# A change to a kernel

A Trainium2 kernel in raw Bass. Each change is traced through the code before it is run; then its result is given, and at the end why.

## The inputs

The reference program's inputs, by name, type and shape:

~~~text
dense_ctx: float32 [1024, 16]
ids: int32 [1024, 32]
tbl_0: float32 [1250, 64]
tbl_1: float32 [12500, 64]
tbl_2: float32 [12500, 64]
tbl_3: float32 [1250, 64]
tbl_4: float32 [125000, 64]
tbl_5: float32 [1250, 64]
tbl_6: float32 [1000, 64]
tbl_7: float32 [12500, 64]
tbl_8: float32 [12500, 64]
tbl_9: float32 [1250, 64]
tbl_10: float32 [12500, 64]
tbl_11: float32 [1250, 64]
tbl_12: float32 [125000, 64]
tbl_13: float32 [125000, 64]
tbl_14: float32 [1000, 64]
tbl_15: float32 [1000, 64]
tbl_16: float32 [12500, 64]
tbl_17: float32 [1000, 64]
tbl_18: float32 [12500, 64]
tbl_19: float32 [1000, 64]
tbl_20: float32 [12500, 64]
tbl_21: float32 [1000, 64]
tbl_22: float32 [1250, 64]
tbl_23: float32 [1000, 64]
tbl_24: float32 [1250, 64]
tbl_25: float32 [1250, 64]
tbl_26: float32 [1000, 64]
tbl_27: float32 [1000, 64]
tbl_28: float32 [1250, 64]
tbl_29: float32 [1000, 64]
tbl_30: float32 [1000, 64]
tbl_31: float32 [1000, 64]
W_top1: float32 [512, 512]
b_top1: float32 [512]
W_top2: float32 [512, 256]
b_top2: float32 [256]
W_top3: float32 [256, 1]
L0_rec_kernel: float32 [64, 496, 64]
~~~

## The kernel

This version passes the check below.

~~~python
import numpy as np
import concourse.bass as bass
from concourse import mybir
from contextlib import ExitStack
BATCH, FIELDS, EMBED, DENSE = 1024, 32, 64, 16
PAIRS = FIELDS * (FIELDS - 1) // 2
HID1, HID2 = 512, 256
P = 128
TILES = FIELDS // 2
SIZE = 256
BLOCKS = BATCH // SIZE
SUBS = SIZE // P
K_ORDER = []
for tile in range(TILES):
    K_ORDER += [((tile, s), (tile, s + 1)) for s in range(0, tile - 1, 2)]
    if tile % 4 == 3:
        K_ORDER.append(((tile - 2, tile - 3), (tile, tile - 1)))
    if tile % 8 == 7:
        K_ORDER.append((tile, None))
NK = len(K_ORDER)
IN_PASSES = [((tile, 0), (tile, 1)) for tile in range(2, TILES)]
DOUBLES = [double for double in K_ORDER if double not in IN_PASSES]
ND = len(DOUBLES)
QUADS = ND // 2
SLOTS = 16
ZGROUPS, ZROWS = 2, 4
NP = len(IN_PASSES) // 2 * SUBS
SUMS = 16
assert NK == 62 and ND == 48 and QUADS == 24 and NP == 14 and len(IN_PASSES) * 8 + DENSE == P
def k_of(d):
    return K_ORDER.index(DOUBLES[d])
def self_tile(tile, bank, half, side):
    return tile - 7 + 4 * side + 2 * bank + (1 - half)
def z_row(d, bank, half, side):
    q, first = divmod(d, 2)
    column_tile = 32 * (2 * first + bank)
    return (side, column_tile + 2 * q + half) if q < SLOTS else (2, column_tile + 16 * side + 2 * (q - SLOTS) + half)
def pass_row(tile, bank, field):
    return 8 * (tile - 2) + 4 * bank + field
def tile_of(d):
    return DOUBLES[d][0] if DOUBLES[d][1] is None else DOUBLES[d][1][0]
def pass_of(j):
    return 2 + 2 * (j // SUBS), j % SUBS
URING, PRING, CRING, RING, LANES = 3, 8, 3, 8, 8
BURST = 4
def quads_behind(n):
    return range(max(0, n // 2 - 3), n // 2 - 1) if n % BURST == BURST - 1 else range(0)
LOOKED_UP = BLOCKS * TILES
def lane_count(m):
    return 32 * SUBS * (m // LANES + 1)
K_FIRST = [min(d for d, double in enumerate(K_ORDER) if (double[1] or double)[0] == tile) for tile in range(2, TILES)] + [NK]
K_AFTER_TILE = [max(0, tile - 3) for tile in range(2, TILES)]
START, TILE_TIME, LANDING = 3.0, 5.0, 2.4
DOUBLE, QUAD, CHANGE, TURN, TRANSPOSE, FILL = 0.86, 0.87, 0.34, 0.2, 0.12, 0.23
class Plan:
    def __init__(self):
        self.order, self.before, self.behind, self.quads, self.sums, self.folded = [], [], [], [], [], []
        self.fill = [0] * LOOKED_UP
        self.now, self.issued, self.there, self.done = 2.5, START, [], []
        self.open, self.passes, self.folds, self.last_fold = [], 0, 0, 0
        for n in range(BLOCKS * ND):
            self.add_double(n)
        while self.open:
            self.add_sums(SUMS, 0)
    def landed(self, m):
        while len(self.there) <= m:
            n = len(self.there)
            self.issued = max(self.issued, self.done[n - RING] if n >= RING else 0) + TILE_TIME
            self.there.append(self.issued + LANDING)
        return self.there[m]
    def count(self):
        m = len(self.done)
        return 2 if m >= TILES and m % 2 == 0 else 1
    def transpose(self, into, count):
        into.append((len(self.done), count))
        self.now += TURN + TRANSPOSE * SUBS * count
        self.done += [self.now] * count
    def append(self, what, before):
        self.order.append(what)
        self.before.append(before)
        self.behind.append([])
        self.quads.append(range(0))
        self.sums.append([])
        self.folded.append(None)
        self.now += DOUBLE
    def add_double(self, n):
        b, d = divmod(n, ND)
        here, needed = [], b * TILES + tile_of(d)
        while len(self.done) <= needed:
            m, count = len(self.done), self.count()
            there = self.landed(m + count - 1)
            if there > self.now:
                self.fill[m] = int(0.8 * (there - self.now) / FILL)
                self.now = there
            self.transpose(here, count)
            self.now += 0.6 if len(self.done) > needed else 0
        self.append((b, d, None), here)
        self.add_sums(6, 2)
        if n % BURST == BURST - 1:
            self.add_pass()
            if len(self.open) < 2:
                self.add_pass()
            if len(self.done) < LOOKED_UP and self.landed(len(self.done) + self.count() - 1) + 1 <= self.now - 2.4:
                self.transpose(self.behind[-1], self.count())
            self.quads[-1] = quads_behind(n)
            self.now += QUAD * len(self.quads[-1]) + CHANGE
            summed = self.passes - len(self.open)
            if summed >= (self.folds + 1) * NP and len(self.order) > self.last_fold + 3:
                self.folded[-1] = self.folds
                self.folds += 1
    def add_pass(self):
        b, j = divmod(self.passes, NP)
        if b < BLOCKS and len(self.open) < CRING and len(self.done) > b * TILES + pass_of(j)[0] + 1:
            self.append((b, None, j), [])
            self.open.append([len(self.order) - 1, b, j, 0])
            self.passes += 1
            self.add_sums(6, 2)
    def add_sums(self, count, distance):
        while count > 0 and self.open and self.open[0][0] <= len(self.order) - 1 - distance:
            n, b, j, first = self.open[0]
            end = min(SUMS, first + count)
            count -= end - first
            self.sums[-1].append((b, j, first, end))
            self.open[0][3] = end
            if end == SUMS:
                self.open.pop(0)
                self.last_fold = len(self.order)
PLAN = Plan()
AT = {what: n for n, what in enumerate(PLAN.order)}
PIECES = len(PLAN.order)
assert PIECES == len(AT) == BLOCKS * (ND + NP)
def tower(nc, ids, tables, kern, dense, w1, b1, w2, b2, w3, out):
    f32, u32 = mybir.dt.float32, mybir.dt.uint32
    ALU, ACT = mybir.AluOpType, mybir.ActivationFunctionType
    with ExitStack() as ctx:
        def sb(name, shape, dt=f32):
            return ctx.enter_context(nc.sbuf_tensor(name, shape, dt))
        def pb(name, shape):
            return ctx.enter_context(nc.psum_tensor(name, shape, f32))
        def sem(name):
            return ctx.enter_context(nc.semaphore(name))
        k_sb = sb("k_sb", [P, NK, 2, P])
        rows = sb("rows", [P, TILES, BATCH])
        nat = sb("nat", [P, RING, SUBS, P])
        nat01 = sb("nat01", [P, 2, SUBS, 2, P])
        prod = sb("prod", [P, PRING, 2, 2, SIZE])
        pass_prod = sb("pass_prod", [P, CRING, 2, 2, SIZE])
        z_nat = sb("z_nat", [P, 2, SUBS, P])
        zT = sb("zT", [P, ZROWS, BATCH])
        by_self = sb("by_self", [P, 2, 2, SIZE])
        w3_sb = sb("w3_sb", [P, HID2 // P])
        b1_sb = sb("b1_sb", [P, HID1 // P])
        b2_sb = sb("b2_sb", [P, HID2 // P])
        y_sb = sb("y_sb", [P, BATCH // 4])
        ids_sb = sb("ids_sb", [P, BATCH // P * FIELDS], u32)
        ident = sb("ident", [P, P])
        sel = sb("sel", [P, 62])
        w1_sb, w2_sb = rows[:, :, 0:P], rows[:, 0:HID1 * HID2 // P // P, P:2 * P]
        k_flat = k_sb.rearrange("p d s n -> p (d s n)")
        def h1T(g, cols):
            return k_flat[:, g * BATCH + cols.start:g * BATCH + cols.stop]
        def h2T(g, cols):
            return k_flat[:, (4 + g) * BATCH + cols.start:(4 + g) * BATCH + cols.stop]
        u_ps = pb("u_ps", [P, URING, 2, 2, SIZE])
        t_ps = pb("t_ps", [P, 2, SUBS, P])
        z_ps = pb("z_ps", [P, 2, SIZE])
        u_flat = u_ps.rearrange("p r h s n -> p (r h) (s n)")
        def h_ps(n):
            return u_flat[:, n % 6, :]
        ids_in, ident_zero, ident_ready = sem("ids_in"), sem("ident_zero"), sem("ident_ready")
        sel_zero, sel_ready = sem("sel_zero"), sem("sel_ready")
        gathered = [sem(f"gathered{s}") for s in range(LANES)]
        transposed, rows_ready, by_self_ready = sem("transposed"), sem("rows_ready"), sem("by_self_ready")
        k_in = [sem(f"k_in{n}") for n in range(TILES)]
        u_ready, prod_ready, summed, z_out = sem("u_ready"), sem("prod_ready"), sem("summed"), sem("z_out")
        z_zero, pass_summed, z_transposed, zT_out = sem("z_zero"), sem("pass_summed"), sem("z_transposed"), sem("zT_out")
        dense_in = [sem(f"dense_in{b}") for b in range(BLOCKS)]
        w1_in, w2_in, small_in = sem("w1_in"), sem("w2_in"), sem("small_in")
        h1_ps_ready, h1_ready, h2_ps_ready, h2_ready = sem("h1_ps_ready"), sem("h1_ready"), sem("h2_ps_ready"), sem("h2_ready")
        y_ps_ready, y_ready, stored = sem("y_ps_ready"), sem("y_ready"), sem("stored")
        def nat_of(m, s):
            b, tile = divmod(m, TILES)
            return nat01[:, b % 2, s, tile, :] if tile < 2 else nat[:, m % RING, s, :]
        def cols_of(b):
            return slice(b * SIZE, (b + 1) * SIZE)
        block_done = [max(AT[b, ND - 1, None], AT[b, None, NP - 1]) + 1 for b in range(BLOCKS)]
        block = ctx.enter_context(nc.Block())
        @block.gpsimd
        def _(pool):
            nc.gpsimd.memset(ident[:], 0.0).then_inc(ident_zero, 1)
            pool.wait_ge(ident_zero, 1)
            nc.gpsimd.affine_select(out=ident[:], in_=ident[:], compare_op=ALU.not_equal, fill=1.0, base=0,
                                    pattern=[[-1, P]], channel_multiplier=1).then_inc(ident_ready, 1)
            pool.wait_ge(ids_in, 16)
            for m in range(LOOKED_UP):
                b, tile = divmod(m, TILES)
                if m >= LANES:
                    pool.wait_ge(transposed, m - LANES + 1)
                if tile == 0 and b >= 2:
                    pool.wait_ge(prod_ready, AT[b - 2, None, NP - 1] + 1)
                for n in range(SUBS):
                    for h in range(2):
                        f = 2 * tile + h
                        col = (b * SUBS + n) * FIELDS + f
                        pool.indirect_dma_start(
                            nat_of(m, n)[:, h * EMBED:(h + 1) * EMBED], None, tables[f],
                            bass.IndirectOffsetOnAxis(ids_sb[:, col:col + 1], 0)).then_inc(gathered[m % LANES], 16)
            for m in range(LOOKED_UP - LANES, LOOKED_UP):
                pool.wait_ge(gathered[m % LANES], lane_count(m))
        @block.sync
        def _(sp):
            sp.dma_start(ids_sb[:], ids).then_inc(ids_in, 16)
            for n, (a, z) in enumerate(zip(K_FIRST, K_FIRST[1:])):
                if K_AFTER_TILE[n]:
                    sp.wait_ge(transposed, K_AFTER_TILE[n])
                sp.dma_start(k_sb[:, a:z], kern[:, a:z]).then_inc(k_in[n + 2], 16)
            sp.dma_start(w3_sb[:], w3).then_inc(small_in, 16)
            sp.dma_start(b1_sb[:], b1).then_inc(small_in, 16)
            sp.dma_start(b2_sb[:], b2).then_inc(small_in, 16)
            sp.wait_ge(z_zero, 1)
            for b in range(2):
                sp.dma_start(z_nat[:, b % 2, :, P - DENSE:P], dense[:, b * SUBS:(b + 1) * SUBS, :]).then_inc(dense_in[b], 16)
            sp.wait_ge(prod_ready, block_done[0])
            sp.dma_start(w1_sb, w1).then_inc(w1_in, 16)
            sp.dma_start(w2_sb, w2).then_inc(w2_in, 16)
            for b in range(2, BLOCKS):
                sp.wait_ge(z_transposed, b - 1)
                sp.dma_start(z_nat[:, b % 2, :, P - DENSE:P], dense[:, b * SUBS:(b + 1) * SUBS, :]).then_inc(dense_in[b], 16)
            sp.wait_ge(y_ready, 4)
            sp.dma_start(out.rearrange("o (k n) -> (o k) n", k=4), y_sb[0:P:32, :]).then_inc(stored, 16)
            sp.wait_ge(stored, 16)
        @block.scalar
        def _(act):
            def rows_out(m, count):
                b, tile = divmod(m, TILES)
                act.wait_ge(transposed, m + count)
                nc.scalar.activation(rows[:, tile:tile + count, cols_of(b)],
                                     t_ps[:, 0:count].rearrange("p t n c -> p t (n c)"), ACT.Copy).then_inc(rows_ready, count)
            def gather_by_self(b, d):
                tile = DOUBLES[d][0]
                act.wait_ge(rows_ready, b * TILES + tile + 1)
                earlier = [n for n, (c, e, _) in enumerate(PLAN.order) if n < AT[b, d, None] and e is not None and DOUBLES[e][1] is None]
                if earlier:
                    act.wait_ge(prod_ready, earlier[-1] + 1)
                flat = by_self.rearrange("p s b n -> p (s b) n")
                for half in range(2):
                    part, t = slice(EMBED * half, EMBED * (half + 1)), self_tile(tile, 0, half, 0)
                    nc.scalar.activation(flat[part], rows[part, t:t + 7:2, cols_of(b)], ACT.Copy).then_inc(by_self_ready, 1)
            def add_along(b, j, first, end):
                tile, s = pass_of(j)
                if first == 0:
                    act.wait_ge(prod_ready, AT[b, None, j] + 1)
                for x in range(first, end):
                    bank, t, field = x // 8, x // 4 % 2, x % 4
                    row = pass_row(tile + t, bank, field)
                    of = pass_prod[:, (b * NP + j) % CRING, bank, t, field * EMBED:(field + 1) * EMBED]
                    op = nc.scalar.activation(of, of, ACT.Copy, accum_out=z_nat[:, b % 2, s, row:row + 1])
                if end == SUMS:
                    op.then_inc(pass_summed, 1)
            def z_evacuate(b, g):
                act.wait_ge(summed, b * QUADS + min(QUADS, (g + 1) * SLOTS))
                if g == 0:
                    nc.scalar.activation(zT[:, 0:2, cols_of(b)], z_ps[:], ACT.Copy).then_inc(z_out, 1)
                else:
                    nc.scalar.activation(zT[:, 2, cols_of(b)], z_ps[:, 0, :], ACT.Copy).then_inc(z_out, 1)
            def zT_evacuate(b):
                act.wait_ge(z_transposed, b + 1)
                nc.scalar.activation(zT[:, ZROWS - 1, cols_of(b)], t_ps[:, 0].rearrange("p n c -> p (n c)"), ACT.Copy).then_inc(zT_out, 1)
            act.wait_ge(z_zero, 1)
            for n, (b, d, j) in enumerate(PLAN.order):
                for m, count in PLAN.before[n]:
                    rows_out(m, count)
                if d is not None and d + 3 < ND and DOUBLES[d + 3][1] is None:
                    gather_by_self(b, d + 3)
                for which in PLAN.sums[n]:
                    add_along(*which)
                for m, count in PLAN.behind[n]:
                    rows_out(m, count)
                for q in PLAN.quads[n]:
                    if q % QUADS in (SLOTS - 1, QUADS - 1):
                        z_evacuate(q // QUADS, q % QUADS // SLOTS)
                if PLAN.folded[n] is not None:
                    zT_evacuate(PLAN.folded[n])
            z_evacuate(BLOCKS - 1, ZGROUPS - 1)
            act.wait_ge(small_in, 48)
            def h1_out(n):
                m, cols = n % 4, slice(n // 4 * 512, (n // 4 + 1) * 512)
                act.wait_ge(h1_ps_ready, n + 1)
                nc.scalar.activation(h1T(m, cols), h_ps(n), ACT.Relu, bias=b1_sb[:, m:m + 1]).then_inc(h1_ready, 1)
            for n in range(8):
                h1_out(n)
            for n in range(4):
                m, cols = n % 2, slice(n // 2 * 512, (n // 2 + 1) * 512)
                act.wait_ge(h2_ps_ready, n + 1)
                nc.scalar.activation(h2T(m, cols), h_ps(8 + n), ACT.Relu, bias=b2_sb[:, m:m + 1]).then_inc(h2_ready, 1)
            act.wait_ge(y_ps_ready, 1)
            for k in (0, 2):
                nc.scalar.activation(y_sb[32 * k:32 * k + 1, :], h_ps(12)[32 * k:32 * k + 1, 0:(BATCH // 4)], ACT.Copy).then_inc(y_ready, 1)
        @block.vector
        def _(dve):
            nc.vector.memset(sel[:], 0.0).then_inc(sel_zero, 1)
            nc.vector.memset(z_nat[:], 0.0).then_inc(z_zero, 1)
            dve.wait_ge(sel_zero, 1)
            nc.vector.memset(sel[0:EMBED, 30:31], 1.0).then_inc(sel_ready, 1)
            nc.vector.memset(sel[EMBED:P, 31:32], 1.0).then_inc(sel_ready, 1)
            def multiply_double(n, b, d):
                u, a = u_ps[:, n % URING], b * ND + d
                to = prod[:, a % PRING]
                dve.wait_ge(u_ready, n + 1)
                if a >= PRING:
                    dve.wait_ge(summed, (a - PRING) // 2 + 1)
                one, two = DOUBLES[d]
                if two is not None:
                    by = rows[:, one[1]:two[1] + 1:two[1] - one[1], cols_of(b)]
                    nc.vector.tensor_tensor(to, u, by.unsqueeze(1).to_broadcast([P, 2, 2, SIZE]), ALU.mult).then_inc(prod_ready, 1)
                else:
                    dve.wait_ge(by_self_ready, 2 * sum(e is not None and DOUBLES[e][1] is None for _, e, _ in PLAN.order[:n + 1]))
                    nc.vector.tensor_tensor(to, u, by_self.rearrange("p s b n -> p b s n"), ALU.mult).then_inc(prod_ready, 1)
            def multiply_pass(n, b, j):
                u, k = u_ps[:, n % URING], b * NP + j
                dve.wait_ge(u_ready, n + 1)
                if k >= CRING:
                    dve.wait_ge(pass_summed, k - CRING + 1)
                by = nat01[:, b % 2, pass_of(j)[1]].rearrange("p t n -> p (t n)").unsqueeze(1).unsqueeze(1)
                nc.vector.tensor_tensor(pass_prod[:, k % CRING], u, by.to_broadcast([P, 2, 2, SIZE]), ALU.mult).then_inc(prod_ready, 1)
            for n, (b, d, j) in enumerate(PLAN.order):
                if d is not None:
                    multiply_double(n, b, d)
                else:
                    multiply_pass(n, b, j)
            dve.wait_ge(y_ps_ready, 1)
            for k in (1, 3):
                nc.vector.tensor_copy(y_sb[32 * k:32 * k + 1, :], h_ps(12)[32 * k:32 * k + 1, 0:(BATCH // 4)]).then_inc(y_ready, 1)
        @block.tensor
        def _(pe):
            def fill(n, count):
                if count and n >= URING:
                    pe.wait_ge(prod_ready, n - URING + 1)
                for _ in range(count):
                    nc.tensor.matmul(u_ps[:, n % URING, 0, 0, 0:P], ident[:], ident[:], start=True, stop=True)
            def transpose(m, count, folds):
                for t in range(m, m + count):
                    pe.wait_ge(gathered[t % LANES], lane_count(t))
                if m > 0:
                    pe.wait_ge(rows_ready, m)
                if folds:
                    pe.wait_ge(zT_out, folds)
                for t in range(count):
                    for s in range(SUBS):
                        op = nc.tensor.transpose(t_ps[:, t, s, :], nat_of(m + t, s), ident[:])
                op.then_inc(transposed, count)
            def fold(b, tiles):
                pe.wait_ge(pass_summed, (b + 1) * NP)
                pe.wait_ge(dense_in[b], 16)
                pe.wait_ge(rows_ready, tiles)
                if b > 0:
                    pe.wait_ge(zT_out, b)
                for s in range(SUBS):
                    op = nc.tensor.transpose(t_ps[:, 0, s, :], z_nat[:, b % 2, s, :], ident[:])
                op.then_inc(z_transposed, 1)
            def interact(n, b, d):
                if n >= URING:
                    pe.wait_ge(prod_ready, n - URING + 1)
                pe.wait_ge(rows_ready, b * TILES + tile_of(d) + 1)
                for side in range(2):
                    u = u_ps[:, n % URING, :, side, :]
                    if DOUBLES[d][1] is not None:
                        tile = DOUBLES[d][side][0]
                        for h in range(2):
                            part = slice(EMBED * h, EMBED * (h + 1))
                            op = nc.tensor.matmul(u[:, h, :], k_sb[part, k_of(d), side, :], rows[part, tile, cols_of(b)], start=True, stop=True)
                    else:
                        for turn in range(2):
                            for h in range(2):
                                bank, half = turn ^ h, 1 - h
                                tile = self_tile(DOUBLES[d][0], bank, half, side)
                                part, into = slice(EMBED * h, EMBED * (h + 1)), slice(EMBED * half, EMBED * (half + 1))
                                op = nc.tensor.matmul(u[into, bank, :], k_sb[part, k_of(d), side, EMBED * turn:EMBED * (turn + 1)],
                                                      rows[part, tile, cols_of(b)], start=True, stop=True)
                op.then_inc(u_ready, 1)
            def interact_pass(n, b, j):
                first, s = pass_of(j)
                at = b * SIZE + s * P
                if n >= URING:
                    pe.wait_ge(prod_ready, n - URING + 1)
                pe.wait_ge(rows_ready, b * TILES + first + 2)
                for t in range(2):
                    k = K_ORDER.index(((first + t, 0), (first + t, 1)))
                    for h in range(2):
                        part = slice(EMBED * h, EMBED * (h + 1))
                        op = nc.tensor.matmul(u_ps[:, n % URING, h, t, :], rows[part, first + t, at:at + P],
                                              k_sb[part, k].rearrange("p s n -> p (s n)"), start=True, stop=True)
                op.then_inc(u_ready, 1)
            def add_up(quad):
                b, q = divmod(quad, QUADS)
                g, slot = divmod(q, SLOTS)
                if slot == 0 and (b, g) != (0, 0):
                    pe.wait_ge(z_out, b * ZGROUPS + g)
                pe.wait_ge(prod_ready, AT[b, 2 * q + 1, None] + 1)
                a, last = 2 * quad, slot == SLOTS - 1 or q == QUADS - 1
                if g == 0:
                    for k in range(4):
                        op = nc.tensor.matmul(z_ps[32 * k:32 * k + 32, :, :], sel[:, 30 - 2 * slot:62 - 2 * slot],
                                              prod[:, (a + k // 2) % PRING, k % 2], start=slot == 0, stop=last)
                else:
                    for side in range(2):
                        row = 16 * side + 2 * slot
                        for k in range(4):
                            op = nc.tensor.matmul(z_ps[32 * k:32 * k + 32, 0, :], sel[:, 30 - row:62 - row],
                                                  prod[:, (a + k // 2) % PRING, k % 2, side], start=slot == side == 0, stop=last and side == 1)
                op.then_inc(summed, 1)
            pe.wait_ge(ident_ready, 1)
            pe.wait_ge(sel_ready, 2)
            k_here, tiles, folds = 1, 0, 0
            for n, (b, d, j) in enumerate(PLAN.order):
                for m, count in PLAN.before[n]:
                    fill(n, PLAN.fill[m])
                    transpose(m, count, folds)
                    tiles += count
                needed = tile_of(d) if d is not None else pass_of(j)[0] + 1
                while k_here < needed:
                    k_here += 1
                    pe.wait_ge(k_in[k_here], 16)
                if d is not None:
                    interact(n, b, d)
                else:
                    interact_pass(n, b, j)
                for m, count in PLAN.behind[n]:
                    transpose(m, count, folds)
                    tiles += count
                for quad in PLAN.quads[n]:
                    add_up(quad)
                if PLAN.folded[n] is not None:
                    fold(PLAN.folded[n], tiles)
                    folds += 1
            for quad in range(BLOCKS * QUADS - BURST // 2, BLOCKS * QUADS):
                add_up(quad)
            def h1_product(n):
                m, cols = n % 4, slice(n // 4 * 512, (n // 4 + 1) * 512)
                for r in range(ZROWS):
                    op = nc.tensor.matmul(h_ps(n), w1_sb[:, r * (HID1 // P) + m, :], zT[:, r, cols], start=r == 0, stop=r == ZROWS - 1)
                op.then_inc(h1_ps_ready, 1)
            pe.wait_ge(w1_in, 16)
            pe.wait_ge(z_out, (BLOCKS - 2) * ZGROUPS)
            pe.wait_ge(zT_out, BLOCKS - 2)
            pe.wait_ge(prod_ready, PIECES)
            for n in range(4):
                h1_product(n)
            pe.wait_ge(z_out, BLOCKS * ZGROUPS)
            pe.wait_ge(zT_out, BLOCKS)
            for n in range(4, 8):
                if n >= 6:
                    pe.wait_ge(h1_ready, n - 5)
                h1_product(n)
            pe.wait_ge(w2_in, 16)
            for n in range(4):
                m, cols = n % 2, slice(n // 2 * 512, (n // 2 + 1) * 512)
                pe.wait_ge(h1_ready, max(4 * (n // 2 + 1), n + 3))
                for g in range(HID1 // P):
                    op = nc.tensor.matmul(h_ps(8 + n), w2_sb[:, g * (HID2 // P) + m, :], h1T(g, cols), start=g == 0, stop=g == HID1 // P - 1)
                op.then_inc(h2_ps_ready, 1)
            pe.wait_ge(small_in, 48)
            pe.wait_ge(h2_ready, 4)
            for g in range(HID2 // P):
                for k in range(4):
                    op = nc.tensor.matmul(h_ps(12)[32 * k:32 * k + 1, 0:(BATCH // 4)], w3_sb[:, g:g + 1], h2T(g, slice(k * (BATCH // 4), (k + 1) * (BATCH // 4))),
                                          start=g == 0, stop=g == HID2 // P - 1)
            op.then_inc(y_ps_ready, 1)
def kernel(**inputs):
    import concourse.bacc as bacc
    from concourse.bass_utils import run_bass_kernel_spmd
    nc = bacc.Bacc("TRN2", target_bir_lowering=False, num_devices=1)
    arrays = {}
    def dram(name, a):
        a = np.ascontiguousarray(a)
        arrays[name] = a
        return nc.dram_tensor(name, a.shape, mybir.dt.from_np(a.dtype), kind="ExternalInput").ap()
    k_in = np.asarray(inputs["L0_rec_kernel"])
    w1_in = np.asarray(inputs["W_top1"])
    first = [r * (2 * FIELDS - r - 1) // 2 - r - 1 for r in range(FIELDS)]
    k_rows = np.zeros((2, EMBED, NK, 2, 2, EMBED), k_in.dtype)
    w1_rows = np.zeros((ZROWS, P, HID1), w1_in.dtype)
    for k, double in enumerate(K_ORDER):
        for side in range(2):
            for bank in range(2):
                for half in range(2):
                    if double[1] is not None:
                        tile, s = double[side]
                        pair = first[2 * s + half] + 2 * tile + bank
                        k_rows[bank, :, k, side, half] = k_in[:, pair]
                    else:
                        t = self_tile(double[0], bank, half, side)
                        pair = first[2 * t] + 2 * t + 1
                        k_rows[1 - half, :, k, side, bank ^ 1 - half] = k_in[:, pair].T if half else k_in[:, pair]
                    if double in DOUBLES:
                        w1_rows[z_row(DOUBLES.index(double), bank, half, side)] = w1_in[pair]
                    else:
                        w1_rows[ZROWS - 1, pass_row(tile, bank, 2 * s + half)] = w1_in[pair]
    w1_rows[ZROWS - 1, P - DENSE:P] = w1_in[PAIRS:]
    ids = np.asarray(inputs["ids"]).reshape(BATCH // P, P, FIELDS).transpose(1, 0, 2).reshape(P, -1).view(np.uint32)
    args = [dram("ids", ids), [dram(f"tbl_{f}", np.asarray(inputs[f"tbl_{f}"])) for f in range(FIELDS)],
            dram("kern", k_rows.reshape(P, NK, 2, P)), dram("dense", np.asarray(inputs["dense_ctx"]).reshape(BATCH // P, P, DENSE).transpose(1, 0, 2)),
            dram("w1", w1_rows.transpose(1, 0, 2).reshape(P, -1, P)), dram("b1", np.asarray(inputs["b_top1"]).reshape(-1, P).T),
            dram("w2", np.asarray(inputs["W_top2"]).reshape(-1, P, HID2).transpose(1, 0, 2).reshape(P, -1, P)),
            dram("b2", np.asarray(inputs["b_top2"]).reshape(-1, P).T),
            dram("w3", np.asarray(inputs["W_top3"]).reshape(-1, P).T)]
    out = nc.dram_tensor("out", (1, BATCH), mybir.dt.float32, kind="ExternalOutput").ap()
    tower(nc, *args, out)
    r = run_bass_kernel_spmd(nc, [arrays], core_ids=[0])
    return r.results[0]["out"].reshape(BATCH, 1)
~~~

## The check

Each version is built for the chip and then run in the instruction-level simulator with its race detector on. The run must end, and the outputs must be finite and agree with the reference within bounds. A version can fail by a data race, a semaphore race, a deadlock, NaN or inf, wrong values, a read of memory that it has not written, or a refusal by the build. The simulator fills memory that was never written with NaN and refuses most reads of bytes that still belong to an earlier tile.

## Change 1, to the kernel above

~~~diff
--- before.py
+++ after.py
@@ -30,7 +30,7 @@
 def k_of(d):
     return K_ORDER.index(DOUBLES[d])
 def self_tile(tile, bank, half, side):
-    return tile - 7 + 4 * side + 2 * bank + (1 - half)
+    return tile - 7 + 4 * side + 2 * bank + half
 def z_row(d, bank, half, side):
     q, first = divmod(d, 2)
     column_tile = 32 * (2 * first + bank)
@@ -50,71 +50,94 @@
     return 32 * SUBS * (m // LANES + 1)
 K_FIRST = [min(d for d, double in enumerate(K_ORDER) if (double[1] or double)[0] == tile) for tile in range(2, TILES)] + [NK]
 K_AFTER_TILE = [max(0, tile - 3) for tile in range(2, TILES)]
-START, TILE_TIME, LANDING = 3.0, 5.0, 2.4
-DOUBLE, QUAD, CHANGE, TURN, TRANSPOSE, FILL = 0.86, 0.87, 0.34, 0.2, 0.12, 0.23
+START, GATHER, LANDING = 3.2, 1.25, 2.35
+PIECE, QUAD, TURN, TRANSPOSE, COPY, FOLD, FILL = 0.87, 0.87, 0.17, 0.33, 0.55, 0.5, 0.23
 class Plan:
     def __init__(self):
         self.order, self.before, self.behind, self.quads, self.sums, self.folded = [], [], [], [], [], []
         self.fill = [0] * LOOKED_UP
-        self.now, self.issued, self.there, self.done = 2.5, START, [], []
-        self.open, self.passes, self.folds, self.last_fold = [], 0, 0, 0
-        for n in range(BLOCKS * ND):
-            self.add_double(n)
+        self.now, self.copied, self.issued, self.there, self.done, self.here = 2.0, 0, START, [], [], []
+        self.open, self.passes, self.folds, self.last_fold, self.doubles = [], 0, 0, 0, 0
+        while self.doubles < BLOCKS * ND:
+            self.step()
         while self.open:
             self.add_sums(SUMS, 0)
     def landed(self, m):
         while len(self.there) <= m:
             n = len(self.there)
-            self.issued = max(self.issued, self.done[n - RING] if n >= RING else 0) + TILE_TIME
-            self.there.append(self.issued + LANDING)
+            self.issued = max(self.issued, self.done[n - RING] if n >= RING else 0) + 2 * SUBS * GATHER
+            self.there.append(self.issued - GATHER + LANDING)
         return self.there[m]
     def count(self):
         m = len(self.done)
         return 2 if m >= TILES and m % 2 == 0 else 1
-    def transpose(self, into, count):
-        into.append((len(self.done), count))
-        self.now += TURN + TRANSPOSE * SUBS * count
+    def next_there(self):
+        return self.landed(len(self.done) + self.count() - 1)
+    def left(self):
+        n = self.doubles
+        while n < BLOCKS * ND and n // ND * TILES + tile_of(n % ND) < len(self.done):
+            n += 1
+        return n - self.doubles
+    def pass_there(self):
+        b, j = divmod(self.passes, NP)
+        return b < BLOCKS and len(self.open) < CRING and len(self.done) > b * TILES + pass_of(j)[0] + 1
+    def transpose(self, into):
+        m, count = len(self.done), self.count()
+        if self.next_there() > self.now:
+            self.fill[m] = int(0.8 * (self.next_there() - self.now) / FILL)
+            self.now = self.next_there()
+        into.append((m, count))
+        self.now += TURN + TRANSPOSE * count
         self.done += [self.now] * count
-    def append(self, what, before):
+        self.copied = self.now + COPY
+    def step(self):
+        left, more = self.left(), len(self.done) < LOOKED_UP
+        if more and (left == 0 or left == 1 and len(self.done) < TILES):
+            if self.next_there() > self.now and self.pass_there():
+                self.add_pass()
+                return
+            self.transpose(self.here)
+            if left == 0:
+                if self.left() and self.pass_there():
+                    self.add_pass()
+                if len(self.done) < TILES or not self.left():
+                    return
+        self.add_double()
+    def append(self, what):
         self.order.append(what)
-        self.before.append(before)
+        self.before.append(self.here)
+        self.here = []
         self.behind.append([])
         self.quads.append(range(0))
         self.sums.append([])
         self.folded.append(None)
-        self.now += DOUBLE
-    def add_double(self, n):
+        self.now += PIECE
+        self.add_sums(6 if len(self.open) == CRING or self.doubles >= (BLOCKS - 1) * ND else 4, 2)
+    def add_double(self):
+        n = self.doubles
         b, d = divmod(n, ND)
-        here, needed = [], b * TILES + tile_of(d)
-        while len(self.done) <= needed:
-            m, count = len(self.done), self.count()
-            there = self.landed(m + count - 1)
-            if there > self.now:
-                self.fill[m] = int(0.8 * (there - self.now) / FILL)
-                self.now = there
-            self.transpose(here, count)
-            self.now += 0.6 if len(self.done) > needed else 0
-        self.append((b, d, None), here)
-        self.add_sums(6, 2)
+        if self.left() and b * TILES + tile_of(d) == len(self.done) - 1:
+            self.now = max(self.now, self.copied)
+        self.append((b, d, None))
+        self.doubles += 1
         if n % BURST == BURST - 1:
-            self.add_pass()
-            if len(self.open) < 2:
+            if self.pass_there():
                 self.add_pass()
-            if len(self.done) < LOOKED_UP and self.landed(len(self.done) + self.count() - 1) + 1 <= self.now - 2.4:
-                self.transpose(self.behind[-1], self.count())
+            if self.pass_there() and len(self.open) < 2:
+                self.add_pass()
+            if len(self.done) < LOOKED_UP and self.next_there() <= self.now - 1.5:
+                self.transpose(self.behind[-1])
             self.quads[-1] = quads_behind(n)
-            self.now += QUAD * len(self.quads[-1]) + CHANGE
-            summed = self.passes - len(self.open)
-            if summed >= (self.folds + 1) * NP and len(self.order) > self.last_fold + 3:
+            self.now += QUAD * len(self.quads[-1]) + 2 * TURN
+            if self.passes - len(self.open) >= (self.folds + 1) * NP and len(self.order) > self.last_fold + 3:
                 self.folded[-1] = self.folds
                 self.folds += 1
+                self.now += FOLD
     def add_pass(self):
         b, j = divmod(self.passes, NP)
-        if b < BLOCKS and len(self.open) < CRING and len(self.done) > b * TILES + pass_of(j)[0] + 1:
-            self.append((b, None, j), [])
-            self.open.append([len(self.order) - 1, b, j, 0])
-            self.passes += 1
-            self.add_sums(6, 2)
+        self.append((b, None, j))
+        self.open.append([len(self.order) - 1, b, j, 0])
+        self.passes += 1
     def add_sums(self, count, distance):
         while count > 0 and self.open and self.open[0][0] <= len(self.order) - 1 - distance:
             n, b, j, first = self.open[0]
@@ -128,7 +151,8 @@
 PLAN = Plan()
 AT = {what: n for n, what in enumerate(PLAN.order)}
 PIECES = len(PLAN.order)
-assert PIECES == len(AT) == BLOCKS * (ND + NP)
+SELFS = [(b, d) for b, d, _ in PLAN.order if d is not None and DOUBLES[d][1] is None]
+assert PIECES == len(AT) == BLOCKS * (ND + NP) and PLAN.folds == BLOCKS
 def tower(nc, ids, tables, kern, dense, w1, b1, w2, b2, w3, out):
     f32, u32 = mybir.dt.float32, mybir.dt.uint32
     ALU, ACT = mybir.AluOpType, mybir.ActivationFunctionType
@@ -170,7 +194,7 @@
         ids_in, ident_zero, ident_ready = sem("ids_in"), sem("ident_zero"), sem("ident_ready")
         sel_zero, sel_ready = sem("sel_zero"), sem("sel_ready")
         gathered = [sem(f"gathered{s}") for s in range(LANES)]
-        transposed, rows_ready, by_self_ready = sem("transposed"), sem("rows_ready"), sem("by_self_ready")
+        transposed, rows_ready, by_self_in = sem("transposed"), sem("rows_ready"), sem("by_self_in")
         k_in = [sem(f"k_in{n}") for n in range(TILES)]
         u_ready, prod_ready, summed, z_out = sem("u_ready"), sem("prod_ready"), sem("summed"), sem("z_out")
         z_zero, pass_summed, z_transposed, zT_out = sem("z_zero"), sem("pass_summed"), sem("z_transposed"), sem("zT_out")
@@ -210,23 +234,42 @@
         @block.sync
         def _(sp):
             sp.dma_start(ids_sb[:], ids).then_inc(ids_in, 16)
-            for n, (a, z) in enumerate(zip(K_FIRST, K_FIRST[1:])):
+            def by_self_load(n):
+                b, d = SELFS[n]
+                tile = DOUBLES[d][0]
+                sp.wait_ge(rows_ready, b * TILES + tile + 1)
+                if n > 0:
+                    sp.wait_ge(prod_ready, AT[SELFS[n - 1] + (None,)] + 1)
+                for bank in range(2):
+                    for half in range(2):
+                        t = self_tile(tile, bank, half, 0)
+                        sp.dma_start(by_self[EMBED * half:EMBED * (half + 1), :, bank, :],
+                                     rows[EMBED * (1 - bank):EMBED * (2 - bank), t:t + 5:4, cols_of(b)]).then_inc(by_self_in, 16)
+            def dense_load(b):
+                sp.dma_start(z_nat[:, b % 2, :, P - DENSE:P], dense[:, b * SUBS:(b + 1) * SUBS, :]).then_inc(dense_in[b], 16)
+            for n, (first, end) in enumerate(zip(K_FIRST, K_FIRST[1:])):
+                if K_AFTER_TILE[n] == 8:
+                    by_self_load(0)
                 if K_AFTER_TILE[n]:
                     sp.wait_ge(transposed, K_AFTER_TILE[n])
-                sp.dma_start(k_sb[:, a:z], kern[:, a:z]).then_inc(k_in[n + 2], 16)
+                sp.dma_start(k_sb[:, first:end], kern[:, first:end]).then_inc(k_in[n + 2], 16)
             sp.dma_start(w3_sb[:], w3).then_inc(small_in, 16)
             sp.dma_start(b1_sb[:], b1).then_inc(small_in, 16)
             sp.dma_start(b2_sb[:], b2).then_inc(small_in, 16)
             sp.wait_ge(z_zero, 1)
-            for b in range(2):
-                sp.dma_start(z_nat[:, b % 2, :, P - DENSE:P], dense[:, b * SUBS:(b + 1) * SUBS, :]).then_inc(dense_in[b], 16)
+            dense_load(0)
+            dense_load(1)
+            by_self_load(1)
             sp.wait_ge(prod_ready, block_done[0])
             sp.dma_start(w1_sb, w1).then_inc(w1_in, 16)
             sp.dma_start(w2_sb, w2).then_inc(w2_in, 16)
-            for b in range(2, BLOCKS):
-                sp.wait_ge(z_transposed, b - 1)
-                sp.dma_start(z_nat[:, b % 2, :, P - DENSE:P], dense[:, b * SUBS:(b + 1) * SUBS, :]).then_inc(dense_in[b], 16)
-            sp.wait_ge(y_ready, 4)
+            for b in range(1, BLOCKS):
+                by_self_load(2 * b)
+                if b + 1 < BLOCKS:
+                    sp.wait_ge(z_transposed, b)
+                    dense_load(b + 1)
+                by_self_load(2 * b + 1)
+            sp.wait_ge(y_ready, 1)
             sp.dma_start(out.rearrange("o (k n) -> (o k) n", k=4), y_sb[0:P:32, :]).then_inc(stored, 16)
             sp.wait_ge(stored, 16)
         @block.scalar
@@ -236,16 +279,6 @@
                 act.wait_ge(transposed, m + count)
                 nc.scalar.activation(rows[:, tile:tile + count, cols_of(b)],
                                      t_ps[:, 0:count].rearrange("p t n c -> p t (n c)"), ACT.Copy).then_inc(rows_ready, count)
-            def gather_by_self(b, d):
-                tile = DOUBLES[d][0]
-                act.wait_ge(rows_ready, b * TILES + tile + 1)
-                earlier = [n for n, (c, e, _) in enumerate(PLAN.order) if n < AT[b, d, None] and e is not None and DOUBLES[e][1] is None]
-                if earlier:
-                    act.wait_ge(prod_ready, earlier[-1] + 1)
-                flat = by_self.rearrange("p s b n -> p (s b) n")
-                for half in range(2):
-                    part, t = slice(EMBED * half, EMBED * (half + 1)), self_tile(tile, 0, half, 0)
-                    nc.scalar.activation(flat[part], rows[part, t:t + 7:2, cols_of(b)], ACT.Copy).then_inc(by_self_ready, 1)
             def add_along(b, j, first, end):
                 tile, s = pass_of(j)
                 if first == 0:
@@ -270,8 +303,6 @@
             for n, (b, d, j) in enumerate(PLAN.order):
                 for m, count in PLAN.before[n]:
                     rows_out(m, count)
-                if d is not None and d + 3 < ND and DOUBLES[d + 3][1] is None:
-                    gather_by_self(b, d + 3)
                 for which in PLAN.sums[n]:
                     add_along(*which)
                 for m, count in PLAN.behind[n]:
@@ -294,8 +325,7 @@
                 act.wait_ge(h2_ps_ready, n + 1)
                 nc.scalar.activation(h2T(m, cols), h_ps(8 + n), ACT.Relu, bias=b2_sb[:, m:m + 1]).then_inc(h2_ready, 1)
             act.wait_ge(y_ps_ready, 1)
-            for k in (0, 2):
-                nc.scalar.activation(y_sb[32 * k:32 * k + 1, :], h_ps(12)[32 * k:32 * k + 1, 0:(BATCH // 4)], ACT.Copy).then_inc(y_ready, 1)
+            nc.scalar.activation(y_sb[0:97, :], h_ps(12)[0:97, 0:(BATCH // 4)], ACT.Copy).then_inc(y_ready, 1)
         @block.vector
         def _(dve):
             nc.vector.memset(sel[:], 0.0).then_inc(sel_zero, 1)
@@ -314,7 +344,7 @@
                     by = rows[:, one[1]:two[1] + 1:two[1] - one[1], cols_of(b)]
                     nc.vector.tensor_tensor(to, u, by.unsqueeze(1).to_broadcast([P, 2, 2, SIZE]), ALU.mult).then_inc(prod_ready, 1)
                 else:
-                    dve.wait_ge(by_self_ready, 2 * sum(e is not None and DOUBLES[e][1] is None for _, e, _ in PLAN.order[:n + 1]))
+                    dve.wait_ge(by_self_in, 64 * (SELFS.index((b, d)) + 1))
                     nc.vector.tensor_tensor(to, u, by_self.rearrange("p s b n -> p b s n"), ALU.mult).then_inc(prod_ready, 1)
             def multiply_pass(n, b, j):
                 u, k = u_ps[:, n % URING], b * NP + j
@@ -328,9 +358,6 @@
                     multiply_double(n, b, d)
                 else:
                     multiply_pass(n, b, j)
-            dve.wait_ge(y_ps_ready, 1)
-            for k in (1, 3):
-                nc.vector.tensor_copy(y_sb[32 * k:32 * k + 1, :], h_ps(12)[32 * k:32 * k + 1, 0:(BATCH // 4)]).then_inc(y_ready, 1)
         @block.tensor
         def _(pe):
             def fill(n, count):
@@ -372,10 +399,10 @@
                     else:
                         for turn in range(2):
                             for h in range(2):
-                                bank, half = turn ^ h, 1 - h
-                                tile = self_tile(DOUBLES[d][0], bank, half, side)
+                                half = turn ^ h
+                                tile = self_tile(DOUBLES[d][0], h, half, side)
                                 part, into = slice(EMBED * h, EMBED * (h + 1)), slice(EMBED * half, EMBED * (half + 1))
-                                op = nc.tensor.matmul(u[into, bank, :], k_sb[part, k_of(d), side, EMBED * turn:EMBED * (turn + 1)],
+                                op = nc.tensor.matmul(u[into, h, :], k_sb[part, k_of(d), side, into],
                                                       rows[part, tile, cols_of(b)], start=True, stop=True)
                 op.then_inc(u_ready, 1)
             def interact_pass(n, b, j):
@@ -491,7 +518,7 @@
                     else:
                         t = self_tile(double[0], bank, half, side)
                         pair = first[2 * t] + 2 * t + 1
-                        k_rows[1 - half, :, k, side, bank ^ 1 - half] = k_in[:, pair].T if half else k_in[:, pair]
+                        k_rows[bank, :, k, side, half] = k_in[:, pair] if bank else k_in[:, pair].T
                     if double in DOUBLES:
                         w1_rows[z_row(DOUBLES.index(double), bank, half, side)] = w1_in[pair]
                     else:
~~~

### Trace

1. Hunks in order.
- `self_tile`: last term is `half` instead of `1 - half`.
- `Plan`: new time constants, `step`, `left`, `pass_there`, `here`; it alters the piece order, `before`/`behind` transposes, fills, sums and folds.
- `SELFS` and an assert on `PLAN.folds`.
- Semaphore `by_self_ready` becomes `by_self_in`.
- SP: `by_self_load` (4 DMAs, rows to by_self), placed among the kernel, dense and weight loads; `y_ready` wait 4 becomes 1.
- ACT: `gather_by_self` removed; one `y_sb[0:97]` copy.
- DVE: waits `by_self_in`; its y copies are removed.
- PE: self matmuls reindexed to bank h. Host: `k_rows` reindexed.

2. Are self-pair values still right? PE now runs `u[into, h, :]` with `k_sb[part, k, side, into]` and `rows[part, self_tile(.., h, half, side)]`. Bank 0 contracts field 2t (partitions 0-63) and must be multiplied by field 2t+1. The load puts `rows[EMBED * (1 - bank)...]` into by_self at `half`, `bank`: for bank 0 that is partitions 64-127, field 2t+1. The old matrix for contraction over part 0 was `.T` (old half=1 gives `k_rows[0]`). The new one is `k_rows[bank, ..., half] = k_in if bank else .T`: bank 0 transposed. It agrees.

3. Tile indices: tile 7, bank 1, half 1, side 0 gives t=3, and `t:t+5:4` gives 3 and 7; side 1 gives 7-7+4+2+1=7. Tile 15: t=11, slice 11:16:4 gives 11, 15. Destination `by_self[64 partitions, :, bank, :]` is [64,2,256], as is the source. The eight values 0..7 each occur once, and `z_row` and w1 use the same bank, half and side. Closed.

4. PE bank hazard: `u_ps[:, slot, h]` is 2*256*4 = 2048 bytes, one bank. Row group h writes only bank h now, so different row tiles never share a bank. Each matmul is a complete group, and a later start clears bits, not data, as the Trainium skill's PSUM page states.

5. Order of by_self. Load n waits `rows_ready >= b*16+tile+1` and, for n>0, prod_ready past the preceding self multiply. DVE waits `64 * (index + 1)`: four DMAs at 16 each, and load n+1 cannot start before that multiply finished. So 64, 128, ..., 512 are met only when all DMAs landed; the DMA page's warning about two in-flight streams sharing a count does not apply. The read of rows by DMA against `w1_sb` (rows columns 0:128) is covered: `block_done[0]` includes double 47, whose multiply waited for load 1.

6. SP is one in-order issuer; can its waits close a cycle? Load 0 sits before the kernel load of tile 11 and needs rows_ready 8. Tiles 2..10 of kern were issued earlier, needing transposed at most 7. Closed. Load 1 needs rows_ready 16 and self 0; all kern loads are issued by then, so PE can arrive.

7. Next, `wait_ge(prod_ready, block_done[0])` stands before load 2, which serves block 1's tile 7. Doubles per tile 3..7 are 1,1,1,2,4, so that self is d=8, global double 56. If pass (0,13) were ordered after double 56, DVE would hang. Bursts end at n=3,7,...,55: fourteen of them before 56. Each adds a pass if fewer than 3 are open and tiles are done.
At n=3 `done` is at least 7, so j 0..3 are available; at n=7 j up to 5. Sums go 4 per piece (6 with three open), and four doubles and the pass give at least 20 against 16 needed, so room appears per burst. Even one per burst reaches j=13 at n=55, before 56; `step` adds more while tiles are awaited (tile m lands at about 9.3+5m in the model). Tile 15 lands near model time 84 and is done before double 40, so j=12 and 13 are available from n=43 at latest. No cycle.

8. Load 3 (double 95) follows `wait_ge(z_transposed, 1)`, the fold of block 0. Does fold 0 come before 95? It needs 14 passes summed and a burst with more than 3 pieces since a close. Block 1's tiles 8..15 bring 39 doubles for 8 passes: about 188 sum places for 128 sums, so idle stretches arise well before its end. Fold 0 falls in the middle or later part of block 1. Likewise fold 1 before double 143. The assert demands all four folds. The exact piece is not computed here, so some doubt remains. The same placement keeps block 2's writes to `z_nat[:, 0]` behind fold 0 in ACT's order.

9. Dense: `dense_load(2)` follows z_transposed 1, and `dense_load(3)` z_transposed 2. Fold 2 needs dense 2, issued after load 2. Load 4 before dense 3 needs self 3, whose load precedes it. b=3 issues loads 6 and 7 without a dense. All eight loads exist.

10. Plan and waits: `here` may hold several transposes before one piece. PE waits `rows_ready, m` on each and ACT walks the same `before` list. Is `add_double` ever called with nothing left? `step` with left 0 transposes and returns while `not self.left()`. Sums for piece n refer to passes at n-2 or earlier, so ACT waits only for pieces PE has issued. `pass_there` tests open<3 before append, so pass k-3's sums lie in earlier pieces and `pass_summed` in `multiply_pass` is reachable.

11. Fills write slot n%3 after `prod_ready, n-2`, and only PE then overwrites it. Repeated fills before one piece are harmless. Gather into nat01 of block 2 waits for pass (0,13), ordered before 56, long before tile 32 is transposed.

12. Tail: `y_sb[0:97]` reads `h_ps(12)`, bank 12%6=0, partitions 0..96. Who wrote partitions 1..31? `h1_product(0)` and `(6)` wrote all 128 partitions and 512 columns of it, so the stale values are finite. Rows 0, 32, 64, 96 are the y sums. ACT may read PSUM and start at 0; `y_ps_ready` orders it. SP stores only `0:P:32`, after `y_ready` 1, the sole increment. The removed DVE copies take their own wait with them.

13. Weighing: values, semaphore counts and tail all close. The riskiest new access is the by_self DMA over bytes DVE reads, closed by `sp.wait_ge(prod_ready, AT[SELFS[n - 1] + (None,)] + 1)` with the 64-count wait. The remaining risk is a hang through SP's order if a fold lands too late. The forecast is a pass.

Verdict before the run: it passes the check (chance of passing: 82 in 100).

### Result

The version deadlocked.

~~~text
DeadlockException: Deadlock detected!
simulate(): machine quiescent with 19 timeline(s) still parked — deadlock:
  Core 0: PE waits for DVE, DVE waits for SP, SP waits for PE.
  Core 0: PE is stuck at I-4162 (EventSemaphore, just before kernel.py:398): prod_ready (Sem133) is 125 and must be >= 126. DVE I-2447 (TensorTensor, kernel.py:348) would add 1, but DVE is stuck at it; 122 more instructions would add to it.
  Core 0: DVE is stuck at I-2447 (TensorTensor, kernel.py:348): by_self_in (Sem115) is 192 and must be
~~~

## Trying a fix

DVE is stuck at a self multiply with `by_self_in` at 192, three loads; the cut threshold is likely 256, load 3. `prod_ready` 125 plus that multiply plus 122 more gives 248, `PIECES`. PE needs 126 for piece 128. SP's wait for PE can only be `sp.wait_ge(z_transposed, b)` with b=1, so fold 0 lies after piece 127, behind double 95. Step 8 doubted this order but judged it safe. The change sums 4 per piece, so a pass closes after four pieces and a burst brings five: `len(self.order) > self.last_fold + 3` keeps failing while passes arrive. A repair must place fold b soon after its 14 passes close. Moving SP's load alone would leave fold 0 able to trail block 2's sums into `z_nat[:, 0]`. Folds 1 and 2 share the rule.

~~~diff
--- before.py
+++ after.py
@@ -130,5 +130,5 @@
             self.quads[-1] = quads_behind(n)
             self.now += QUAD * len(self.quads[-1]) + 2 * TURN
-            if self.passes - len(self.open) >= (self.folds + 1) * NP and len(self.order) > self.last_fold + 3:
+            if self.passes - len(self.open) >= (self.folds + 1) * NP:
                 self.folded[-1] = self.folds
                 self.folds += 1
~~~

Fold 0 now follows the first burst after pass 13's sums, well before double 95; at most three passes are open, so fold b also precedes block b+2's sums. Its `pass_summed` wait is reachable: those sums precede it in ACT's list and use pieces at least two back. Dense 2 and 3 load after folds 0 and 1, before folds 2 and 3. Earlier `FOLD` additions shift the modelled order slightly, which could expose another order fault, but the waits follow the plan. Chance of passing: 88 in 100.

The patched version passed the check.

The run confirms that the deadlock is gone and the values agree; the patched version was not run on a chip. The patch cures the fault: the plan now places the folds earlier. It gives up the gap of more than three pieces between a pass's last sum and a fold, so PE may wait on `pass_summed` for sums of the same piece. `last_fold` is now written but never read; changing what resets it would have been another place.

## Why change 1 failed

The deciding rule comes from the code: each engine meets its waits in order, so a load behind a fold's semaphore cannot feed a product that PE needs before that fold. A chip would hang too. In the passing kernel a like fold rule stood, but ACT filled `by_self` without waiting for SP or a fold.

The trace in hindsight. Step 8 went wrong. It held the right cycle in view and then wrote "idle stretches arise well before its end. Fold 0 falls in the middle or later part of block 1". It compared 188 sum places with 128 sums as totals, counted only block 1's passes, and never tested when `last_fold` moves against when a burst tests it. With one pass per burst, appended at piece p, the sums fall at p+2 to p+5 and the counter becomes p+6, just as the next burst tests it: no gap. This is one worked period; the whole order of the plan was not printed. The 125 finished products are 95 doubles and 30 passes, so two of block 2's passes were already ordered.

Step 8's claim that fold 0 precedes block 2's writes to `z_nat[:, 0]` was equally unchecked. `add_along` itself has no wait on `z_transposed`, so an early overwrite is likely a second fault, which no run showed. The patched version's earlier fold keeps it away by the plan's order, and the pass agrees with that in the simulator only. Step 13 named the hang as the remaining risk but forecast a pass.

To carry over. When a change places a load on an in-order queue behind a wait for an event that a generated plan schedules, compute the piece of that event and of the load's consumer. Run one steady period of the plan's condition, including what resets its counter, instead of comparing totals.
